# A change to a kernel

A Trainium2 kernel in raw Bass. Each change is traced through the code before it is run; then its result is given, and at the end why.

## The inputs

From the reference program:

~~~python
kernel_name = 'mk_vit_tower_postln_d1_tok_img1024_r4_ba3360'
~~~

The reference program's inputs, by name, type and shape:

~~~text
x: float32 [32, 3, 96, 96]
L0_tok_W: float32 [256, 768]
L0_tok_b: float32 [256]
L0_attn_bv_q: float32 [16, 16]
L0_attn_bv_k: float32 [16, 16]
L0_attn_bv_v: float32 [16, 16]
L0_ffn_gate_w: float32 [8, 256]
L0_ffn_gate_b: float32 [8]
L0_ffn_w1: float32 [8, 256, 352]
L0_ffn_b1: float32 [8, 352]
L0_ffn_w3: float32 [8, 256, 352]
L0_ffn_b3: float32 [8, 352]
L0_ffn_w2: float32 [8, 352, 256]
L0_ffn_b2: float32 [8, 256]
L0_ffn_sw1: float32 [256, 352]
L0_ffn_sb1: float32 [352]
L0_ffn_sw3: float32 [256, 352]
L0_ffn_sb3: float32 [352]
L0_ffn_sw2: float32 [352, 256]
L0_ffn_sb2: float32 [256]
~~~

## The kernel

This version passes the check below. Parts that the changes do not touch are left out, as marked.

~~~python
from contextlib import ExitStack
import concourse.bass as bass
from concourse import mybir
F32 = mybir.dt.float32
BF16 = mybir.dt.bfloat16
I32 = mybir.dt.int32
ALU = mybir.AluOpType
ACT = mybir.ActivationFunctionType
AX = mybir.AxisListType
P = 128
EPS = 1e-5
MASKED = -1e30
def vit_layer(nc, patches_T, tok_wT, tok_b, bq, bk, bv_row, gate_wT, gate_b,
              w1, b1, w3, b3, w2, b2, sw1, sw3, sb13_T, sw2, sb2, out):
    K_IN, TOK = patches_T.shape
    D = tok_wT.shape[1]
    IMG = 36
    KC = K_IN // P
    C = D // P
    NH, HD = 16, 16
    HPC = P // HD
    GROUPS = P // 32
    BH = 4
    E, _, HID = w1.shape
    SH = E
    NE = E + 1
    TT = 3 * IMG
    NA = -(-TOK // TT)
    LAST = TOK - (NA - 1) * TT
    CH = 3 * TT
    CHUNKS = [(s, min(CH, TOK - s)) for s in range(0, TOK, CH)]
    NT = TOK // P
    TOP = 2
    R = (TOP * TOK - E) // P + E
    H2 = 2 * HID
    GRP = 3
    GT = GRP * P
    HC = [(s, min(P, HID - s)) for s in range(0, HID, P)]
    NHC = len(HC)
    h1_dram = nc.dram_tensor("h1_rows", (TOK, D), F32).ap()
    y_dram = nc.dram_tensor("y_rows", (TOP * TOK + R * P, D), F32).ap()
    with ExitStack() as ctx:
        def sb(name, shape, dt=F32):
            return ctx.enter_context(nc.sbuf_tensor(name, shape, dt))
        def sem(name):
            return ctx.enter_context(nc.semaphore(name))
        ident = sb("ident", [P, P])
# ... lines 48 to 51 left out
        before = sb("before", [P, P], BF16)
# ... lines 53 to 55 left out
        part_f = sb("part_f", [P, 1])
# ... lines 57 to 60 left out
        iota_f = sb("iota_f", [P, P])
# ... lines 62 to 64 left out
        wT = sb("wT", [P, KC, D])
# ... lines 66 to 76 left out
        w2s = sb("w2s", [P, NHC, NE * D])
        hT_acc = sb("hT_acc", [P, C * TOK])
        hT = hT_acc[:, :].rearrange("p (c t) -> p c t", c=C)
        acc = hT_acc[:, :].rearrange("p (t d) -> p t d", t=NT)
        htok = sb("htok", [P, NA, D])
        resid = htok
        h1T = sb("h1T", [P, C, TOK])
# ... lines 84 to 86 left out
        hsT = gath[:, TOP * NT * D:TOP * NT * D + 2 * NHC * GT].rearrange("p (u m t) -> p u m t", u=2, m=NHC)
        yg = gath[:, 0:TOP * NT * D].rearrange("p (t k d) -> p t k d", t=NT, k=TOP)
        QN = C * HPC * TT
        AN = NH * TT
        VN = NH * 32
        BN = max(2 * (QN + AN + VN), E * H2 + NE * D)
# ... lines 93 to 105 left out
        stats2 = sb("stats2", [P, NT, 6])
        mv2 = sb("mv2", [P, NT, 2])
        var_eps2 = sb("var_eps2", [P, NT])
        rstd2 = sb("rstd2", [P, NT])
        route_at = [0]
        def route_f(n):
            route_at[0] += n
            return gath[:, route_at[0] - n:route_at[0]]
# ... lines 114 to 125 left out
        rw = sb("rw", [P, TOP, NT])
        tmp = sb("tmp", [P, TOP, NT, E])
# ... lines 128 to 138 left out
        hi_f = sb("hi_f", [P, TOP * NT])
        lo_f = sb("lo_f", [P, TOP * NT])
        in_tile = route_f(TOP * NT * R).rearrange("p (i r) -> p i r", r=R)
        at_pos = route_f(TOP * NT * P // 2).bitcast(BF16).rearrange("p (i q) -> p i q", q=P)
        ids = route_f(TOP * NT * 2 * R).bitcast(BF16).rearrange("p (i r) -> p i r", r=4 * R)
# ... lines 144 to 146 left out
        dest_f = sb("dest_f", [P, R])
        dest = sb("dest", [P, R], I32)
        cmp_e = route_f(R * E).rearrange("p (r e) -> p r e", e=E)
        eid_f = sb("eid_f", [P, R])
        eid_c = sb("eid_c", [P, R])
        eid = sb("eid", [P, R], I32)
        xT = sb("xT", [P, 2, C * P])
        work = sb("work", [P, 6 * HID])
        up1 = work[:, 0:HID]
        up3 = work[:, HID:2 * HID]
        gated = work[:, 2 * HID:4 * HID].rearrange("p (u n) -> p u n", u=2)
        hid = work[:, 4 * HID:6 * HID].rearrange("p (u n) -> p u n", u=2)
        sup1 = work[:, 0:2 * GT].rearrange("p (u t) -> p u t", u=2)
# ... lines 160 to 162 left out
        ps_lo = ctx.enter_context(nc.psum_tensor("ps_lo", [P, 4, 512], F32))
        ps_hi = ctx.enter_context(nc.psum_tensor("ps_hi", [P, 4, 512], F32))
# ... lines 165 to 183 left out
        zT_ready = sem("zT_ready")
# ... lines 185 to 192 left out
        h1T_ready = sem("h1T_ready")
        logits_done = sem("logits_done")
        shifted_ready = sem("shifted_ready")
        exp_done = sem("exp_done")
        sel_ready = sem("sel_ready")
        prefix_done = sem("prefix_done")
        onehot_ready = sem("onehot_ready")
        index_done = sem("index_done")
        eid_ready = sem("eid_ready")
        spare_ready = sem("spare_ready")
        idx_ready = sem("idx_ready")
        dest_ready = sem("dest_ready")
        xg_loaded = [sem(f"xg_loaded{i}") for i in range(2)]
        xtr_done = sem("xtr_done")
        xT_ready = sem("xT_ready")
# ... lines 208 to 210 left out
        sgated_ready = sem("sgated_ready")
# ... lines 212 to 217 left out
        hidT_ready = sem("hidT_ready")
        mm2_done = sem("mm2_done")
        y_ready = sem("y_ready")
        resid_ready = sem("resid_ready")
        y_stored = [sem(f"y_stored{i}") for i in range(2)]
        yg_loaded = [sem(f"yg_loaded{i}") for i in range(NT)]
        mix0_ready = sem("mix0_ready")
        mix_ready = sem("mix_ready")
        stats2_ready = sem("stats2_ready")
        mv2_ready = sem("mv2_ready")
        vareps2_ready = sem("vareps2_ready")
        rstd2_ready = sem("rstd2_ready")
        final_ready = sem("final_ready")
        out_stored = sem("out_stored")
        SF = 2 * GRP
        NS = NT + R
        BATCHES = [(0, NT - 3), (NT - 3, NT)]
        LOOP0 = 4
        LOOP1 = R - 1
        def shared_place(t):
            return t if t < SF else t + R
        def bank_pair(i):
            return (i + i // (2 * NHC)) % 2
        def small_inputs():
            return [(bias_d[:, :], tok_b), (qk[:, 0, :], bq), (qk[:, 1, :], bk),
                    (vrow[:, :], bv_row.partition_broadcast(P)),
                    (gwT[:, :, :], gate_wT.rearrange("(c p) e -> p c e", p=P)),
                    (gb[:, :], gate_b.partition_broadcast(P))]
        block = ctx.enter_context(nc.Block())
        @block.sync
        def _(sp):
            sp.dma_start(wT[:, :, :], tok_wT.rearrange("(k p) d -> p k d", p=P)).then_inc(wT_loaded, 16)
            for n, (s, m) in enumerate(CHUNKS):
                sp.dma_start(patch[:, :, s:s + m],
                             patches_T[:, s:s + m].rearrange("(k p) t -> p k t", p=P)).then_inc(patch_loaded[n], 16)
                if n == 0:
                    for dst, src in small_inputs():
                        sp.dma_start(dst, src).then_inc(small_loaded, 16)
            full_rows = (HID // P) * P
            sp.dma_start(sb13[:, :, :], sb13_T).then_inc(sbias_loaded, 16)
            for e, (a, c, d) in [(SH, (sw1, sw3, sw2))] + [(e, (w1[e], w3[e], w2[e])) for e in range(E)]:
                for i, w in enumerate((a, c)):
                    sp.dma_start(w13[:, :, e * H2 + i * HID:e * H2 + (i + 1) * HID],
                                 w.rearrange("(c p) n -> p c n", p=P)).then_inc(weights_loaded, 16)
                sp.dma_start(w2s[:, 0:HID // P, e * D:(e + 1) * D],
                             d[0:full_rows, :].rearrange("(c p) n -> p c n", p=P)).then_inc(weights_loaded, 16)
                sp.dma_start(w2s[0:HID - full_rows, NHC - 1, e * D:(e + 1) * D],
                             d[full_rows:HID, :]).then_inc(weights_loaded, 16)
            with sp.Fori(0, NA - 1) as t:
                sp.wait_ge(h1_ready, t + 1)
                sp.dma_start(h1_dram[bass.ds(t * TT, TT), :], htok[0:TT, bass.ds(t, 1), :]).then_inc(h1_stored, 16)
            sp.wait_ge(h1_ready, NA)
            sp.dma_start(h1_dram[(NA - 1) * TT:TOK, :], htok[0:LAST, NA - 1, :]).then_inc(h1_stored, 16)
            sp.wait_ge(av_done, NA)
            sp.dma_start(b2b[:, SH * D:(SH + 1) * D], sb2.partition_broadcast(P)).then_inc(sb2_loaded, 16)
            sp.wait_ge(h1_stored, 16 * NA)
            sp.wait_ge(h1tr_done, NA)
            sp.dma_start(resid[:, 0:NT, :], h1_dram.rearrange("(t p) d -> p t d", p=P)).then_inc(resid_loaded, 16)
            for i, b in enumerate((b1, b3)):
                sp.dma_start(b13[:, 0:E * H2].rearrange("p (e x) -> p e x", e=E)[:, :, i * HID:(i + 1) * HID],
                             b.partition_broadcast(P)).then_inc(rbias_loaded, 16)
            sp.dma_start(b2b[:, 0:E * D].rearrange("p (e x) -> p e x", e=E),
                         b2.partition_broadcast(P)).then_inc(rbias_loaded, 16)
            sp.wait_ge(y_stored[0], 16 * ((R + 1) // 2))
            sp.wait_ge(y_stored[1], 16 * (R // 2))
            for t in range(NT):
                sp.dma_start(yg[:, t, :, :], y_dram[TOP * t * P:TOP * (t + 1) * P, :].rearrange(
                    "(p k) d -> p k d", k=TOP)).then_inc(yg_loaded[t], 16)
            with sp.Fori(0, NT) as t:
                sp.wait_ge(final_ready, t + 1)
                sp.dma_start(out[bass.ds(t * P, P), :], acc[:, bass.ds(t, 1), :]).then_inc(out_stored, 16)
            sp.wait_ge(out_stored, 16 * NT)
        @block.gpsimd
        def _(pool):
            chain = [0]
            def link(ins):
                chain[0] += 1
                ins.then_inc(pool_chain, 1)
                pool.wait_ge(pool_chain, chain[0])
            nc.gpsimd.memset(half_neg[:, :], -0.5)
            nc.gpsimd.memset(eps[:, :], EPS)
# ... lines 299 to 318 left out
            link(nc.gpsimd.tensor_copy(part_f[:, :], part[:, :]))
            nc.gpsimd.memset(sel[:, NT, :], 0.0).then_inc(consts_ready, 1)
            def inverse_deviation(t, u, rows):
                pool.wait_ge(mv_ready, t + 1)
                nc.gpsimd.tensor_tensor(var_eps[0:rows, u, :], mv[0:rows, u, 1:2], eps[0:rows, :],
                                        ALU.add).then_inc(vareps_ready, 1)
                pool.wait_ge(vareps_ready, t + 1)
                nc.gpsimd.tensor_tensor(rstd[0:rows, u, :], var_eps[0:rows, u, :], half_neg[0:rows, :],
                                        ALU.pow).then_inc(rstd_ready, 1)
            nc.gpsimd.iota(idx[:, :], [[P, R]], base=TOP * TOK, channel_multiplier=1).then_inc(pool_chain, 1)
            pool.wait_ge(pool_chain, chain[0] + 1)
            nc.gpsimd.tensor_copy(spare[:, :], idx[:, :]).then_inc(spare_ready, 1)
            with pool.Fori(0, NA - 2, 2) as t:
                inverse_deviation(t, 0, TT)
                inverse_deviation(t + 1, 1, TT)
            inverse_deviation(NA - 1, 0, LAST)
            pool.wait_ge(sb2_loaded, 16)
            pool.wait_ge(resid_loaded, 16)
            for g in range(NT // GRP):
                r = resid[:, g * GRP:(g + 1) * GRP, :]
                nc.gpsimd.tensor_tensor(r, r, b2b[:, SH * D:(SH + 1) * D].unsqueeze(1).broadcast_to([P, GRP, D]),
                                        ALU.add).then_inc(resid_ready, 1)
            def gather(r):
                if r >= 2:
                    pool.wait_ge(xg_loaded[r % 2], 16 * (r // 2))
                    pool.wait_ge(xtr_done, r - 1)
                nc.gpsimd.indirect_dma_start(
                    out=xg[:, r % 2, :], out_offset=None, in_=h1_dram,
                    in_offset=bass.IndirectOffsetOnAxis(ap=idx[:, r:r + 1], axis=0),
                ).then_inc(xg_loaded[r % 2], 16)
            def scatter(r):
                pool.wait_ge(y_ready, SF + r + 1)
                nc.gpsimd.indirect_dma_start(
                    out=y_dram, out_offset=bass.IndirectOffsetOnAxis(ap=dest[:, r:r + 1], axis=0),
                    in_=yb[:, r % 2, :], in_offset=None,
                ).then_inc(y_stored[r % 2], 16)
            pool.wait_ge(h1_stored, 16 * NA)
            pool.wait_ge(idx_ready, 1)
            LAG = 5
            for r in range(R + LAG):
                if r < R:
                    gather(r)
                if r == LAG:
                    pool.wait_ge(dest_ready, 1)
                if r >= LAG:
                    scatter(r - LAG)
            for i, (a, b) in enumerate(BATCHES):
                pool.wait_ge(mv2_ready, b)
                nc.gpsimd.tensor_tensor(var_eps2[:, a:b], mv2[:, a:b, 1], eps[:, :].broadcast_to([P, b - a]),
                                        ALU.add).then_inc(vareps2_ready, 1)
                pool.wait_ge(vareps2_ready, i + 1)
                nc.gpsimd.tensor_tensor(rstd2[:, a:b], var_eps2[:, a:b], half_neg[:, :].broadcast_to([P, b - a]),
                                        ALU.pow).then_inc(rstd2_ready, 1)
        @block.scalar
        def _(act):
            act.wait_ge(small_loaded, 16 * len(small_inputs()))
            for n, (s, m) in enumerate(CHUNKS):
                for c in range(C):
                    act.wait_ge(embed_done, C * n + c + 1)
                    nc.scalar.activation(hT[:, c, s:s + m], ps_hi[:, (n % 2) * C + c, 0:m], ACT.Identity,
                                         bias=bias_d[:, c:c + 1]).then_inc(hT_ready, 1)
            def sigmoid(t, u, rows):
                act.wait_ge(scores_done, t + 1)
                if not isinstance(t, int) or t >= 2:
                    act.wait_ge(av_done, t - 1)
                nc.scalar.activation(
                    att[u][0:rows, :, 0:BH * rows], ps_lo[0:rows, :, 0:BH * rows],
                    ACT.Sigmoid).then_inc(sig_done, 1)
            def keep_h1T(t, rows):
                act.wait_ge(h1tr_done, t + 1)
                nc.scalar.activation(h1T[:, :, bass.ds(t * TT, rows)],
                                     ps_hi[:, 3, 0:C * rows].rearrange("p (c t) -> p c t", c=C),
                                     ACT.Copy).then_inc(h1T_ready, 1)
            sigmoid(0, 0, TT)
            sigmoid(1, 1, TT)
# ... lines 394 to 405 left out
            def shared_up1(i):
                rows, u, m = HC[i % NHC][1], bank_pair(i), i % NHC
                act.wait_ge(sup_done, i + 1)
                if i >= 2:
                    act.wait_ge(sgated_ready, i - 1)
                if i == 2 * NHC:
                    act.wait_ge(gated_ready, R)
                    act.wait_ge(hid_ready, R)
                nc.scalar.activation(sup1[0:rows, u, :], ps_lo[0:rows, 2 * u, 0:GT], ACT.Identity,
                                     bias=sb13[0:rows, 0, m:m + 1]).then_inc(sup1_ready, 1)
            def shared_silu(i):
                rows, u, g, m = HC[i % NHC][1], bank_pair(i), i // NHC, i % NHC
                act.wait_ge(sgated_ready, i + 1)
                if i == 2 * NHC:
                    act.wait_ge(mm2_done, GRP)
                nc.scalar.activation(hsT[0:rows, g % 2, m, :], sgated[0:rows, u, :],
                                     ACT.Silu).then_inc(shid_ready, 1)
            act.wait_ge(sbias_loaded, 16)
            shared_up1(0)
            keep_h1T(NA - 1, LAST)
            act.wait_ge(shifted_ready, 1)
            nc.scalar.activation(lex[:, :, :], lg[:, :, :], ACT.Exp).then_inc(exp_done, 1)
            shared_up1(1)
# ... lines 429 to 433 left out
            def keep_xT(r, u):
                act.wait_ge(xtr_done, r + 1)
                if not isinstance(r, int) or r >= 2:
                    act.wait_ge(mm1_done, r - 1)
                nc.scalar.activation(xT[:, u, :], ps_hi[:, 0, 0:C * P], ACT.Copy).then_inc(xT_ready, 1)
            def silu(r, u):
                act.wait_ge(gated_ready, r + 1)
                if not isinstance(r, int) or r >= 2:
                    act.wait_ge(htr_done, r - 1)
                nc.scalar.activation(hid[:, u, :], gated[:, u, :], ACT.Silu).then_inc(hid_ready, 1)
            def keep_hidT(r, u):
                act.wait_ge(htr_done, r + 1)
                if not isinstance(r, int) or r >= 2:
                    act.wait_ge(mm2_done, SF + r - 1)
                nc.scalar.activation(hidT[:, u, 0:NHC - 1, :], ps_hi[:, 1, 0:(NHC - 1) * P], ACT.Copy)
                rows = HC[-1][1]
                nc.scalar.activation(hidT[0:rows, u, NHC - 1, :], ps_hi[0:rows, 1, (NHC - 1) * P:NHC * P],
                                     ACT.Copy).then_inc(hidT_ready, 1)
            def step(r, u):
                if not isinstance(r, int) or r + 1 < R:
                    keep_xT(r + 1, 1 - u)
                if not isinstance(r, int) or r >= 1:
                    keep_hidT(r - 1, 1 - u)
                silu(r, u)
            keep_xT(0, 0)
            for r in range(LOOP0):
                step(r, r % 2)
            with act.Fori(LOOP0, LOOP1 - 1, 2) as r:
                step(r, 0)
                step(r + 1, 1)
            for r in range(LOOP1, R):
# ... lines 465 to 472 left out
        def _(dve):
            chain = [0]
            def link(ins):
                chain[0] += 1
                ins.then_inc(dve_chain, 1)
                dve.wait_ge(dve_chain, chain[0])
# ... lines 479 to 483 left out
            v.tensor_scalar(full[:, :], iota_f[:, 0:NT], float(P), None, ALU.mult)
            dve.wait_ge(small_loaded, 16 * len(small_inputs()))
            for i in range(2):
                v.tensor_scalar(sgn[:, i, :], qk[:, i, :], 0.0, None, ALU.is_gt)
# ... lines 488 to 496 left out
            def queries(t, u, rows):
                if not isinstance(t, int) or t >= 2:
                    dve.wait_ge(scores_done, t - 1)
                for c in range(C):
                    last = v.tensor_tensor(qx[u][:, c, :, 0:rows],
                                           hT[:, bass.ds(c, 1), bass.ds(t * TT, rows)].broadcast_to([P, HPC, rows]),
                                           sel_qk[:, c, :].unsqueeze(2).broadcast_to([P, HPC, rows]), ALU.mult)
                last.then_inc(q_ready, 1)
# ... lines 505 to 515 left out
            def residual(t, u, rows):
                dve.wait_ge(av_done, t + 1)
                if not isinstance(t, int) or t >= 2:
                    dve.wait_ge(ztr_done, t - 1)
                v.tensor_tensor(zT[:, u, 0:C * rows].rearrange("p (c t) -> p c t", c=C),
                                ps_hi[:, 0, 0:C * rows].rearrange("p (c t) -> p c t", c=C),
                                hT[:, :, bass.ds(t * TT, rows)], ALU.add).then_inc(zT_ready, 1)
            def moments(t, u, rows):
                dve.wait_ge(ztr_done, t + 1)
                v.bn_stats(stats[0:rows, u, :], ps_hi[0:rows, 1, 0:D]).then_inc(stats_ready, 1)
                dve.wait_ge(consts_ready, 1)
                dve.wait_ge(stats_ready, t + 1)
                v.bn_aggr(mv[0:rows, u, :], stats[0:rows, u, :]).then_inc(mv_ready, 1)
            def normalise(t, u, rows):
                dve.wait_ge(rstd_ready, t + 1)
                v.tensor_scalar(htok[0:rows, bass.ds(t, 1), :], ps_hi[0:rows, 1, 0:D],
                                mv[0:rows, u, 0:1], rstd[0:rows, u, :], ALU.subtract,
                                ALU.mult).then_inc(h1_ready, 1)
            def tile(t, u, rows, next_rows, after_rows=TT):
                if after_rows:
# ... lines 536 to 543 left out
            for i in range(2):
                link(v.memset(vt[i][:, :], 0.0))
            dve.wait_ge(hT_ready, C * len(CHUNKS))
            queries(0, 0, TT)
            queries(1, 1, TT)
# ... lines 549 to 572 left out
            def compare():
                other = biased[:, :, :].unsqueeze(2).broadcast_to([P, NT, E, E])
                own = biased[:, :, :].unsqueeze(3).broadcast_to([P, NT, E, E])
                v.tensor_tensor(pair_a[:, :, :, :], other, own, ALU.is_gt)
                link(v.tensor_tensor(pair_b[:, :, :, :], other, own, ALU.is_equal))
            def select():
# ... lines 579 to 581 left out
                link(v.tensor_reduce(rank[:, :, :], pair_a[:, :, :, :], AX.X, ALU.add))
                v.tensor_scalar(sel[:, 0:NT, :], rank[:, :, :], float(TOP), None, ALU.is_lt).then_inc(sel_ready, 1)
                for k in range(TOP):
                    last = v.tensor_scalar(hot[:, k, :, :], rank[:, :, :], float(k), None, ALU.is_equal)
                link(last)
                link(v.tensor_tensor(tmp[:, :, :, :], hot[:, :, :, :],
                                     probs[:, :, :].unsqueeze(1).broadcast_to([P, TOP, NT, E]), ALU.mult))
                link(v.tensor_reduce(rw[:, :, :], tmp[:, :, :, :], AX.X, ALU.add))
            def gate(r, u):
                e = dve.value_load(eid[0:1, bass.ds(r, 1)], min_val=0, max_val=E - 1)
                dve.wait_ge(mm1_done, r + 1)
                if not isinstance(r, int) or r >= 1:
                    dve.wait_ge(gated_ready, r)
                for i, (dst, done) in enumerate(((up1, up1_ready), (up3, up3_ready))):
                    v.tensor_tensor(dst, ps_lo[:, u * 2 + i, 0:HID], b13[:, bass.ds(e * H2 + i * HID, HID)],
                                    ALU.add).then_inc(done, 1)
                dve.wait_ge(up1_ready, r + 1)
                dve.wait_ge(up3_ready, r + 1)
                if isinstance(r, int) and r == 0:
                    dve.wait_ge(shid_ready, 2 * NHC)
                if not isinstance(r, int) or r >= 2:
                    dve.wait_ge(hid_ready, r - 1)
                v.tensor_tensor(gated[:, u, :], up1, up3, ALU.mult).then_inc(gated_ready, 1)
            def keep_y(r, u):
                dve.wait_ge(mm2_done, SF + r + 1)
                e = dve.value_load(eid[0:1, bass.ds(r, 1)], min_val=0, max_val=E - 1)
                if not isinstance(r, int) or r >= 2:
                    dve.wait_ge(y_stored[u], r // 2 * 16 if isinstance(r, int) else (r - u) * 8)
                v.tensor_tensor(yb[:, u, :], ps_hi[:, 3, 0:D], b2b[:, bass.ds(e * D, D)],
                                ALU.add).then_inc(y_ready, 1)
            def shared_gate(i):
                rows, u, m = HC[i % NHC][1], bank_pair(i), i % NHC
                dve.wait_ge(sup1_ready, i + 1)
                if i >= 2:
                    dve.wait_ge(shid_ready, i - 1)
                if i == 2 * NHC:
                    dve.wait_ge(hid_ready, R)
                    dve.wait_ge(htr_done, R)
                v.scalar_tensor_tensor(out=sgated[0:rows, u, :], in0=ps_lo[0:rows, 2 * u + 1, 0:GT],
                                       scalar=sb13[0:rows, 1, m:m + 1], in1=sup1[0:rows, u, :],
                                       op0=ALU.add, op1=ALU.mult).then_inc(sgated_ready, 1)
            def keep_shared(t):
                dve.wait_ge(mm2_done, shared_place(t) + 1)
                dve.wait_ge(resid_ready, t // GRP + 1)
                v.tensor_tensor(acc[:, t, :], ps_hi[:, 3, 0:D], resid[:, t, :], ALU.add).then_inc(y_ready, 1)
            def step(r, u):
                gate(r, u)
                if not isinstance(r, int) or r >= 2:
                    keep_y(r - 2, u)
            def find_slots():
                dve.wait_ge(prefix_done, 1)
                count = ps_hi[:, 2, NT * E:NT * E + E]
                link(v.tensor_tensor(cmp_n[:, :, :], count.unsqueeze(2).broadcast_to([P, E, NT]),
                                     full[:, :].unsqueeze(1).broadcast_to([P, E, NT]), ALU.is_gt))
                link(v.tensor_reduce(ntile[:, :], cmp_n[:, :, :], AX.X, ALU.add))
                link(v.tensor_tensor(cmp_c[:, :, :], ntile[:, :].unsqueeze(1).broadcast_to([P, E, E]),
                                     tri_i[:, :, :], ALU.mult))
                link(v.tensor_reduce(tstart[:, :], cmp_c[:, :, :], AX.X, ALU.add))
                link(v.tensor_tensor(tend[:, :], tstart[:, :], ntile[:, :], ALU.add))
                link(v.tensor_tensor(cmp_e[:, :, :], iota_f[:, 0:R].unsqueeze(2).broadcast_to([P, R, E]),
                                     tend[:, :].unsqueeze(1).broadcast_to([P, R, E]), ALU.is_ge))
                link(v.tensor_reduce(eid_f[:, :], cmp_e[:, :, :], AX.X, ALU.add))
                link(v.tensor_scalar(eid_c[:, :], eid_f[:, :], float(E - 1), None, ALU.min))
                v.tensor_copy(eid[:, :], eid_c[:, :]).then_inc(eid_ready, 1)
                link(v.tensor_scalar(tstart[:, :], tstart[:, :], float(P), None, ALU.mult))
                link(v.tensor_tensor(place[:, :, :], ps_hi[:, 2, 0:NT * E].rearrange("p (t e) -> p t e", e=E),
                                     tstart[:, :].unsqueeze(1).broadcast_to([P, NT, E]), ALU.add))
                link(v.tensor_tensor(tmp[:, :, :, :], hot[:, :, :, :],
                                     place[:, :, :].unsqueeze(1).broadcast_to([P, TOP, NT, E]), ALU.mult))
                link(v.tensor_reduce(slot_f[:, :, :], tmp[:, :, :, :], AX.X, ALU.add))
                link(v.tensor_copy(slot[:, :], slot_f[:, :, :].rearrange("p k t -> p (k t)")))
                v.tensor_scalar(slot_hi[:, :], slot[:, :], 7, None, ALU.arith_shift_right)
                link(v.tensor_scalar(slot_lo[:, :], slot[:, :], P - 1, None, ALU.bitwise_and))
                v.tensor_copy(hi_f[:, :], slot_hi[:, :])
                link(v.tensor_copy(lo_f[:, :], slot_lo[:, :]))
            def one_hots():
                n = TOP * NT
                v.tensor_tensor(at_pos[:, :, :], iota_f[:, :].unsqueeze(1).broadcast_to([P, n, P]),
                                lo_f[:, :].unsqueeze(2).broadcast_to([P, n, P]), ALU.is_equal)
                link(v.tensor_tensor(in_tile[:, :, :], iota_f[:, 0:R].unsqueeze(1).broadcast_to([P, n, R]),
                                     hi_f[:, :].unsqueeze(2).broadcast_to([P, n, R]), ALU.is_equal))
                v.tensor_scalar(ids[:, :, 0:R], in_tile[:, :, :], part_f[:, :], None, ALU.mult)
                v.tensor_copy(ids[:, :, 3 * R:4 * R], in_tile[:, :, :])
                v.memset(ids[:, 0:NT, 2 * R:3 * R], 0.0)
                v.tensor_copy(ids[:, NT:2 * NT, 2 * R:3 * R], in_tile[:, NT:2 * NT, :])
                for k in range(TOP):
                    last = v.tensor_tensor(ids[:, k * NT:(k + 1) * NT, R:2 * R], in_tile[:, k * NT:(k + 1) * NT, :],
                                           iota_f[:, 0:NT].unsqueeze(2).broadcast_to([P, NT, R]), ALU.mult)
                last.then_inc(onehot_ready, 1)
            def find_tokens():
                dve.wait_ge(index_done, 1)
                link(v.tensor_copy(idx_f[:, :], ps_hi[:, 2, 0:4 * R]))
                link(v.scalar_tensor_tensor(out=idx_f[:, 0:R], in0=idx_f[:, R:2 * R], scalar=float(P),
                                            in1=idx_f[:, 0:R], op0=ALU.mult, op1=ALU.add))
                dve.wait_ge(spare_ready, 1)
                v.tensor_copy(idx[:, :], idx_f[:, 0:R]).then_inc(idx_ready, 1)
            def find_rows():
                link(v.scalar_tensor_tensor(out=dest_f[:, :], in0=idx_f[:, 0:R], scalar=float(TOP),
                                            in1=idx_f[:, 2 * R:3 * R], op0=ALU.mult, op1=ALU.add))
                link(v.tensor_tensor(dest_f[:, :], dest_f[:, :], spare[:, :], ALU.subtract))
                link(v.tensor_tensor(dest_f[:, :], dest_f[:, :], idx_f[:, 3 * R:4 * R], ALU.mult))
                link(v.tensor_tensor(dest_f[:, :], dest_f[:, :], spare[:, :], ALU.add))
                v.tensor_copy(dest[:, :], dest_f[:, :]).then_inc(dest_ready, 1)
# ... lines 685 to 688 left out
            compare()
            shared_gate(2)
            select()
            shared_gate(3)
            find_slots()
            keep_shared(0)
            shared_gate(4)
            one_hots()
            keep_shared(1)
            shared_gate(5)
            keep_shared(2)
            find_tokens()
            keep_shared(3)
            find_rows()
            keep_shared(4)
            dve.wait_ge(eid_ready, 1)
# ... lines 705 to 713 left out
                step(r, r % 2)
            keep_y(R - 2, (R - 2) % 2)
            shared_gate(6)
            keep_y(R - 1, (R - 1) % 2)
            shared_gate(7)
            shared_gate(8)
            def combine(t):
                dve.wait_ge(yg_loaded[t], 16)
                dve.wait_ge(y_ready, shared_place(t) + 1)
                for k, done in enumerate((mix0_ready, mix_ready)):
                    v.scalar_tensor_tensor(out=acc[:, t, :], in0=yg[:, t, k, :], scalar=rw[:, k, t:t + 1],
                                           in1=acc[:, t, :], op0=ALU.mult, op1=ALU.add).then_inc(done, 1)
                    dve.wait_ge(done, t + 1)
                v.bn_stats(stats2[:, t, :], acc[:, t, :]).then_inc(stats2_ready, 1)
                dve.wait_ge(stats2_ready, t + 1)
                v.bn_aggr(mv2[:, t, :], stats2[:, t, :]).then_inc(mv2_ready, 1)
            def finish(i):
                dve.wait_ge(rstd2_ready, i + 1)
                for t in range(*BATCHES[i]):
                    v.tensor_scalar(acc[:, t, :], acc[:, t, :], mv2[:, t, 0:1], rstd2[:, t:t + 1],
                                    ALU.subtract, ALU.mult).then_inc(final_ready, 1)
            for t in range(NT - 3):
                combine(t)
                if t < GRP:
                    keep_shared(SF + t)
            for t in range(NT - 3, NT):
                combine(t)
                if t == NT - 3:
                    finish(0)
            finish(1)
        @block.tensor
        def _(pe):
            mm = nc.tensor.matmul
            pe.wait_ge(wT_loaded, 16)
            for n, (s, m) in enumerate(CHUNKS):
                pe.wait_ge(patch_loaded[n], 16)
                if n >= 2:
# ... lines 751 to 768 left out
            def to_tokens(t, rows):
                if t >= 1:
                    pe.wait_ge(v_ready, t)
                for c in range(C):
                    last = nc.tensor.transpose(ps_hi[0:rows, 2, c * P:(c + 1) * P], hT[:, c, bass.ds(t * TT, rows)],
                                               ident[:, :])
                last.then_inc(tr_done, 1)
            def attend(t, u, rows):
                pe.wait_ge(sig_done, t + 1)
                pe.wait_ge(v_ready, t + 1)
                if t >= 1:
                    pe.wait_ge(zT_ready, t)
                for c in range(C):
                    for j in range(2):
# ... lines 783 to 789 left out
            def z_transpose(t, u, rows):
                pe.wait_ge(zT_ready, t + 1)
                if t >= 1:
                    pe.wait_ge(h1_ready, t)
# ... lines 794 to 805 left out
            def logits(t):
                pe.wait_ge(h1T_ready, t + 1)
                lo, hi = t * TT // P, (TOK if t == NA - 1 else (t + 1) * TT) // P
                for k in range(lo, hi):
                    for c in range(C):
                        last = mm(ps_hi[:, 2, D + k * E:D + (k + 1) * E], h1T[:, c, k * P:(k + 1) * P], gwT[:, c, :],
                                  start=(c == 0), stop=(c == C - 1))
                if t == NA - 1:
                    last.then_inc(logits_done, 1)
            def x_transpose(r, u):
                pe.wait_ge(xg_loaded[u], 16 * (r // 2 + 1) if isinstance(r, int) else (r - u + 2) * 8)
                if not isinstance(r, int) or r >= 1:
                    pe.wait_ge(xT_ready, r)
                for c in range(C):
                    last = nc.tensor.transpose(ps_hi[:, 0, c * P:(c + 1) * P],
                                               xg[:, u, c * P:(c + 1) * P], ident[:, :])
                last.then_inc(xtr_done, 1)
            def up(r, u):
                e = pe.value_load(eid[0:1, bass.ds(r, 1)], min_val=0, max_val=E - 1)
                pe.wait_ge(xT_ready, r + 1)
                if isinstance(r, int) and r < 2:
                    pe.wait_ge(sgated_ready, 2 * NHC - 1 + r)
                else:
                    pe.wait_ge(gated_ready, r - 1)
# ... lines 830 to 834 left out
            def hid_transpose(r, u):
                pe.wait_ge(hid_ready, r + 1)
                if not isinstance(r, int) or r >= 1:
                    pe.wait_ge(hidT_ready, r)
                for j, (s, m) in enumerate(HC):
                    last = nc.tensor.transpose(ps_hi[0:m, 1, j * P:(j + 1) * P], hid[:, u, s:s + m], ident[:, :])
                last.then_inc(htr_done, 1)
            def down(r, u):
                e = pe.value_load(eid[0:1, bass.ds(r, 1)], min_val=0, max_val=E - 1)
                pe.wait_ge(hidT_ready, r + 1)
                pe.wait_ge(y_ready, SF + r)
                for j, (s, m) in enumerate(HC):
                    last = mm(ps_hi[:, 3, 0:D], hidT[0:m, u, j, :], w2s[0:m, j, bass.ds(e * D, D)],
                              start=(j == 0), stop=(j == NHC - 1))
                last.then_inc(mm2_done, 1)
            def step(r, u):
                up(r, u)
                if not isinstance(r, int) or r + 1 < R:
                    x_transpose(r + 1, 1 - u)
                if not isinstance(r, int) or r >= 1:
                    hid_transpose(r - 1, 1 - u)
                if not isinstance(r, int) or r >= 2:
                    down(r - 2, u)
            def shared_up(i):
                g, m, u = i // NHC, i % NHC, bank_pair(i)
                s, rows = HC[m]
                if i < 2:
                    pe.wait_ge(sig_done, NA)
                elif i == 2 * NHC:
                    pe.wait_ge(gated_ready, R - 1)
                elif i == 2 * NHC + 1:
                    pe.wait_ge(gated_ready, R)
                else:
                    pe.wait_ge(sgated_ready, i - 1)
                for j in range(2):
                    at = SH * H2 + j * HID + s
                    for c in range(C):
                        last = mm(ps_lo[0:rows, 2 * u + j, 0:GT], w13[:, c, at:at + rows],
                                  h1T[:, c, g * GT:(g + 1) * GT], start=(c == 0), stop=(c == C - 1))
                last.then_inc(sup_done, 1)
            def shared_down(t):
                g, x = t // GRP, t % GRP * P
                pe.wait_ge(shid_ready, NHC * (g + 1))
                if t == 0:
                    pe.wait_ge(h1T_ready, NA)
                else:
                    pe.wait_ge(y_ready, shared_place(t))
                for j, (s, m) in enumerate(HC):
                    last = mm(ps_hi[:, 3, 0:D], hsT[0:m, g % 2, j, x:x + P], w2s[0:m, j, SH * D:(SH + 1) * D],
                              start=(j == 0), stop=(j == NHC - 1))
                last.then_inc(mm2_done, 1)
            def prefix():
                pe.wait_ge(sel_ready, 1)
                mm(ps_hi[:, 2, 0:(NT + 1) * E], before[:, :], sel[:, :, :], start=True, stop=False)
                for t in range(NT):
                    last = mm(ps_hi[:, 2, (t + 1) * E:(NT + 1) * E].rearrange("p (t e) -> p t e", e=E), ones_bf[:, :],
                              sel[:, t, :].unsqueeze(1).broadcast_to([P, NT - t, E]), start=False, stop=(t == NT - 1))
                last.then_inc(prefix_done, 1)
            def slot_tokens():
                pe.wait_ge(onehot_ready, 1)
                for i in range(TOP * NT):
                    last = mm(ps_hi[:, 2, 0:4 * R], at_pos[:, i, :], ids[:, i, :], start=(i == 0),
                              stop=(i == TOP * NT - 1))
                last.then_inc(index_done, 1)
            pe.wait_ge(consts_ready, 1)
            pe.wait_ge(hT_ready, C * len(CHUNKS))
            rows = [TT] * (NA - 1) + [LAST]
            scores(0, TT)
# ... lines 903 to 947 left out
                step(r + 1, 1)
            for r in range(LOOP1, R):
                step(r, r % 2)
            shared_up(2 * NHC)
            hid_transpose(R - 1, (R - 1) % 2)
            down(R - 2, (R - 2) % 2)
            shared_up(2 * NHC + 1)
            down(R - 1, (R - 1) % 2)
            shared_up(2 * NHC + 2)
            for t in range(SF, NT):
                shared_down(t)
_IN = ["patches_T", "tok_wT", "tok_b", "bq", "bk", "bv_row", "gate_wT", "gate_b", "w1", "b1", "w3", "b3",
       "w2", "b2", "sw1", "sw3", "sb13_T", "sw2", "sb2"]
def kernel(**inputs):
    import numpy as np
    import concourse.bacc as bacc
    from concourse.bass_utils import run_bass_kernel_spmd
    a = {n.replace("L0_", ""): np.asarray(x) for n, x in inputs.items()}
    B, C, H, W = a["x"].shape
    PS = 16
    h, w = H // PS, W // PS
    D = a["tok_W"].shape[0]
    laid = {
        "patches_T": a["x"].reshape(B, C, h, PS, w, PS).transpose(1, 3, 5, 0, 2, 4).reshape(C * PS * PS, B * h * w),
        "tok_wT": a["tok_W"].T,
        "tok_b": a["tok_b"].reshape(D // P, P).T,
        "bq": a["attn_bv_q"].reshape(D // P, P).T,
        "bk": a["attn_bv_k"].reshape(D // P, P).T,
        "bv_row": a["attn_bv_v"].reshape(D),
        "gate_wT": a["ffn_gate_w"].T,
        "sb13_T": np.stack([np.pad(a["ffn_" + n], (0, -len(a["ffn_" + n]) % P)).reshape(-1, P).T
                            for n in ("sb1", "sb3")], axis=1),
        **{n: a["ffn_" + n] for n in _IN[7:] if n != "sb13_T"},
    }
    nc = bacc.Bacc("TRN2", target_bir_lowering=False, num_devices=1)
    arrays, args = {}, []
    for n in _IN:
        x = np.ascontiguousarray(laid[n])
        arrays[f"in_{n}"] = x
        args.append(nc.dram_tensor(f"in_{n}", x.shape, mybir.dt.from_np(x.dtype), kind="ExternalInput").ap())
    out = nc.dram_tensor("out", (B * h * w, D), F32, kind="ExternalOutput").ap()
    vit_layer(nc, *args, out)
    r = run_bass_kernel_spmd(nc, [arrays], core_ids=[0])
    return r.results[0]["out"].reshape(B, h * w, D)
~~~

## The check

Each version is built for the chip and then run in the instruction-level simulator with its race detector on. The run must end, and the outputs must be finite and agree with the reference within bounds. A version can fail by a data race, a semaphore race, a deadlock, NaN or inf, wrong values, a read of memory that it has not written, or a refusal by the build. The simulator fills memory that was never written with NaN and refuses most reads of bytes that still belong to an earlier tile. The race detector takes semaphore waits and drains, with what follows from them, as order. Queue order serves between TensorE's matmuls and transposes, except in the row-tile case below; on another engine it does not order a compute instruction's write after an earlier compute instruction's read, whatever the distance. It also counts as data races, when nothing orders them, two engines on one PSUM bank and 32-partition quadrant, reads included; two matmuls from different row tiles of one tiling mode into one bank and quadrant; and two Pool instructions in which different Q7 cores both read or both write the same 16 partitions, the cores being counted from each operand's start partition. A wait on an engine's compute instruction covers its earlier compute instructions. Most reads of SBUF or PSUM bytes last written under another tensor's name are refused, padding included.

## Change 1, to the kernel above

~~~diff
--- before.py
+++ after.py
@@ -150,6 +150,8 @@
         eid_f = sb("eid_f", [P, R])
         eid_c = sb("eid_c", [P, R])
         eid = sb("eid", [P, R], I32)
+        diag = [wT[:, :, :].rearrange("p k d -> p (k d)").rearrange("p (t k q) -> p t k q", t=6, k=TOP),
+                h1T[:, 0, 0:(NT - 6) * TOP * P].rearrange("p (t k q) -> p t k q", t=NT - 6, k=TOP)]
         xT = sb("xT", [P, 2, C * P])
         work = sb("work", [P, 6 * HID])
         up1 = work[:, 0:HID]
@@ -196,7 +198,11 @@
         exp_done = sem("exp_done")
         sel_ready = sem("sel_ready")
         prefix_done = sem("prefix_done")
-        onehot_ready = sem("onehot_ready")
+        in_tile_ready = sem("in_tile_ready")
+        ids_ready = sem("ids_ready")
+        at_pos_ready = sem("at_pos_ready")
+        rw_ready = sem("rw_ready")
+        diag_ready = sem("diag_ready")
         index_done = sem("index_done")
         eid_ready = sem("eid_ready")
         spare_ready = sem("spare_ready")
@@ -221,8 +227,7 @@
         resid_ready = sem("resid_ready")
         y_stored = [sem(f"y_stored{i}") for i in range(2)]
         yg_loaded = [sem(f"yg_loaded{i}") for i in range(NT)]
-        mix0_ready = sem("mix0_ready")
-        mix_ready = sem("mix_ready")
+        sum_done = sem("sum_done")
         stats2_ready = sem("stats2_ready")
         mv2_ready = sem("mv2_ready")
         vareps2_ready = sem("vareps2_ready")
@@ -231,13 +236,18 @@
         out_stored = sem("out_stored")
         SF = 2 * GRP
         NS = NT + R
-        BATCHES = [(0, NT - 3), (NT - 3, NT)]
+        BATCHES = [(t, t + GRP) for t in range(0, NT, GRP)]
         LOOP0 = 4
         LOOP1 = R - 1
         def shared_place(t):
             return t if t < SF else t + R
         def bank_pair(i):
             return (i + i // (2 * NHC)) % 2
+        def y_bank(t):
+            return ps_hi[:, 0 if t % 2 == 1 and t != SF - 1 else 3, 0:D]
+        def sum_bank(t):
+            return ([ps_hi[:, i, 0:D] for i in (2, 1)] + [ps_lo[:, i, 0:D] for i in range(4)] +
+                    [ps_hi[:, i, 0:D] for i in (0, 3)])[t % 8]
         def small_inputs():
             return [(bias_d[:, :], tok_b), (qk[:, 0, :], bq), (qk[:, 1, :], bk),
                     (vrow[:, :], bv_row.partition_broadcast(P)),
@@ -283,10 +293,11 @@
             for t in range(NT):
                 sp.dma_start(yg[:, t, :, :], y_dram[TOP * t * P:TOP * (t + 1) * P, :].rearrange(
                     "(p k) d -> p k d", k=TOP)).then_inc(yg_loaded[t], 16)
-            with sp.Fori(0, NT) as t:
-                sp.wait_ge(final_ready, t + 1)
-                sp.dma_start(out[bass.ds(t * P, P), :], acc[:, bass.ds(t, 1), :]).then_inc(out_stored, 16)
-            sp.wait_ge(out_stored, 16 * NT)
+            for a, b in BATCHES:
+                sp.wait_ge(final_ready, b)
+                sp.dma_start(out[a * P:b * P, :].rearrange("(t p) d -> p t d", p=P),
+                             acc[:, a:b, :]).then_inc(out_stored, 16)
+            sp.wait_ge(out_stored, 16 * len(BATCHES))
         @block.gpsimd
         def _(pool):
             chain = [0]
@@ -352,6 +363,15 @@
                     out=y_dram, out_offset=bass.IndirectOffsetOnAxis(ap=dest[:, r:r + 1], axis=0),
                     in_=yb[:, r % 2, :], in_offset=None,
                 ).then_inc(y_stored[r % 2], 16)
+            nc.gpsimd.memset(ids[:, 0:NT, 2 * R:3 * R], 0.0)
+            pool.wait_ge(in_tile_ready, 1)
+            nc.gpsimd.tensor_tensor(ids[:, :, 0:R], in_tile[:, :, :],
+                                    part_f[:, :].unsqueeze(1).broadcast_to([P, TOP * NT, R]), ALU.mult)
+            for k in range(TOP):
+                nc.gpsimd.tensor_tensor(ids[:, k * NT:(k + 1) * NT, R:2 * R], in_tile[:, k * NT:(k + 1) * NT, :],
+                                        iota_f[:, 0:NT].unsqueeze(2).broadcast_to([P, NT, R]), ALU.mult)
+            nc.gpsimd.tensor_copy(ids[:, NT:2 * NT, 2 * R:3 * R], in_tile[:, NT:2 * NT, :])
+            nc.gpsimd.tensor_copy(ids[:, :, 3 * R:4 * R], in_tile[:, :, :]).then_inc(ids_ready, 1)
             pool.wait_ge(h1_stored, 16 * NA)
             pool.wait_ge(idx_ready, 1)
             LAG = 5
@@ -455,6 +475,11 @@
                 if not isinstance(r, int) or r >= 1:
                     keep_hidT(r - 1, 1 - u)
                 silu(r, u)
+            act.wait_ge(rw_ready, 1)
+            for t in range(NT):
+                for k in range(TOP):
+                    nc.scalar.activation(diag[t // 6][:, t % 6, k, :], ident[:, :], ACT.Copy,
+                                         scale=rw[:, k, t:t + 1]).then_inc(diag_ready, 1)
             keep_xT(0, 0)
             for r in range(LOOP0):
                 step(r, r % 2)
@@ -586,7 +611,7 @@
                 link(last)
                 link(v.tensor_tensor(tmp[:, :, :, :], hot[:, :, :, :],
                                      probs[:, :, :].unsqueeze(1).broadcast_to([P, TOP, NT, E]), ALU.mult))
-                link(v.tensor_reduce(rw[:, :, :], tmp[:, :, :, :], AX.X, ALU.add))
+                v.tensor_reduce(rw[:, :, :], tmp[:, :, :, :], AX.X, ALU.add).then_inc(rw_ready, 1)
             def gate(r, u):
                 e = dve.value_load(eid[0:1, bass.ds(r, 1)], min_val=0, max_val=E - 1)
                 dve.wait_ge(mm1_done, r + 1)
@@ -623,7 +648,7 @@
             def keep_shared(t):
                 dve.wait_ge(mm2_done, shared_place(t) + 1)
                 dve.wait_ge(resid_ready, t // GRP + 1)
-                v.tensor_tensor(acc[:, t, :], ps_hi[:, 3, 0:D], resid[:, t, :], ALU.add).then_inc(y_ready, 1)
+                v.tensor_tensor(acc[:, t, :], y_bank(t), resid[:, t, :], ALU.add).then_inc(y_ready, 1)
             def step(r, u):
                 gate(r, u)
                 if not isinstance(r, int) or r >= 2:
@@ -643,6 +668,8 @@
                 link(v.tensor_reduce(eid_f[:, :], cmp_e[:, :, :], AX.X, ALU.add))
                 link(v.tensor_scalar(eid_c[:, :], eid_f[:, :], float(E - 1), None, ALU.min))
                 v.tensor_copy(eid[:, :], eid_c[:, :]).then_inc(eid_ready, 1)
+            def token_slots():
+                dve.wait_ge(rw_ready, 1)
                 link(v.tensor_scalar(tstart[:, :], tstart[:, :], float(P), None, ALU.mult))
                 link(v.tensor_tensor(place[:, :, :], ps_hi[:, 2, 0:NT * E].rearrange("p (t e) -> p t e", e=E),
                                      tstart[:, :].unsqueeze(1).broadcast_to([P, NT, E]), ALU.add))
@@ -654,20 +681,16 @@
                 link(v.tensor_scalar(slot_lo[:, :], slot[:, :], P - 1, None, ALU.bitwise_and))
                 v.tensor_copy(hi_f[:, :], slot_hi[:, :])
                 link(v.tensor_copy(lo_f[:, :], slot_lo[:, :]))
-            def one_hots():
-                n = TOP * NT
-                v.tensor_tensor(at_pos[:, :, :], iota_f[:, :].unsqueeze(1).broadcast_to([P, n, P]),
-                                lo_f[:, :].unsqueeze(2).broadcast_to([P, n, P]), ALU.is_equal)
-                link(v.tensor_tensor(in_tile[:, :, :], iota_f[:, 0:R].unsqueeze(1).broadcast_to([P, n, R]),
-                                     hi_f[:, :].unsqueeze(2).broadcast_to([P, n, R]), ALU.is_equal))
-                v.tensor_scalar(ids[:, :, 0:R], in_tile[:, :, :], part_f[:, :], None, ALU.mult)
-                v.tensor_copy(ids[:, :, 3 * R:4 * R], in_tile[:, :, :])
-                v.memset(ids[:, 0:NT, 2 * R:3 * R], 0.0)
-                v.tensor_copy(ids[:, NT:2 * NT, 2 * R:3 * R], in_tile[:, NT:2 * NT, :])
-                for k in range(TOP):
-                    last = v.tensor_tensor(ids[:, k * NT:(k + 1) * NT, R:2 * R], in_tile[:, k * NT:(k + 1) * NT, :],
-                                           iota_f[:, 0:NT].unsqueeze(2).broadcast_to([P, NT, R]), ALU.mult)
-                last.then_inc(onehot_ready, 1)
+                v.tensor_tensor(in_tile[:, :, :], iota_f[:, 0:R].unsqueeze(1).broadcast_to([P, TOP * NT, R]),
+                                hi_f[:, :].unsqueeze(2).broadcast_to([P, TOP * NT, R]),
+                                ALU.is_equal).then_inc(in_tile_ready, 1)
+            def positions(k):
+                last = v.tensor_tensor(at_pos[:, k * NT:(k + 1) * NT, :],
+                                       iota_f[:, :].unsqueeze(1).broadcast_to([P, NT, P]),
+                                       lo_f[:, k * NT:(k + 1) * NT].unsqueeze(2).broadcast_to([P, NT, P]),
+                                       ALU.is_equal)
+                if k == TOP - 1:
+                    last.then_inc(at_pos_ready, 1)
             def find_tokens():
                 dve.wait_ge(index_done, 1)
                 link(v.tensor_copy(idx_f[:, :], ps_hi[:, 2, 0:4 * R]))
@@ -692,9 +715,11 @@
             shared_gate(3)
             find_slots()
             keep_shared(0)
+            token_slots()
             shared_gate(4)
-            one_hots()
+            positions(0)
             keep_shared(1)
+            positions(1)
             shared_gate(5)
             keep_shared(2)
             find_tokens()
@@ -717,30 +742,26 @@
             keep_y(R - 1, (R - 1) % 2)
             shared_gate(7)
             shared_gate(8)
-            def combine(t):
-                dve.wait_ge(yg_loaded[t], 16)
-                dve.wait_ge(y_ready, shared_place(t) + 1)
-                for k, done in enumerate((mix0_ready, mix_ready)):
-                    v.scalar_tensor_tensor(out=acc[:, t, :], in0=yg[:, t, k, :], scalar=rw[:, k, t:t + 1],
-                                           in1=acc[:, t, :], op0=ALU.mult, op1=ALU.add).then_inc(done, 1)
-                    dve.wait_ge(done, t + 1)
-                v.bn_stats(stats2[:, t, :], acc[:, t, :]).then_inc(stats2_ready, 1)
+            for t in range(SF, NT):
+                keep_shared(t)
+            def moments2(t):
+                dve.wait_ge(sum_done, t + 1)
+                v.bn_stats(stats2[:, t, :], sum_bank(t)).then_inc(stats2_ready, 1)
                 dve.wait_ge(stats2_ready, t + 1)
                 v.bn_aggr(mv2[:, t, :], stats2[:, t, :]).then_inc(mv2_ready, 1)
             def finish(i):
                 dve.wait_ge(rstd2_ready, i + 1)
                 for t in range(*BATCHES[i]):
-                    v.tensor_scalar(acc[:, t, :], acc[:, t, :], mv2[:, t, 0:1], rstd2[:, t:t + 1],
+                    v.tensor_scalar(acc[:, t, :], sum_bank(t), mv2[:, t, 0:1], rstd2[:, t:t + 1],
                                     ALU.subtract, ALU.mult).then_inc(final_ready, 1)
-            for t in range(NT - 3):
-                combine(t)
-                if t < GRP:
-                    keep_shared(SF + t)
-            for t in range(NT - 3, NT):
-                combine(t)
-                if t == NT - 3:
-                    finish(0)
+            for t in range(5):
+                moments2(t)
+            finish(0)
+            for t in range(5, 8):
+                moments2(t)
             finish(1)
+            moments2(8)
+            finish(2)
         @block.tensor
         def _(pe):
             mm = nc.tensor.matmul
@@ -813,6 +834,8 @@
                 if t == NA - 1:
                     last.then_inc(logits_done, 1)
             def x_transpose(r, u):
+                if isinstance(r, int) and r == 0:
+                    pe.wait_ge(y_ready, SF - 2)
                 pe.wait_ge(xg_loaded[u], 16 * (r // 2 + 1) if isinstance(r, int) else (r - u + 2) * 8)
                 if not isinstance(r, int) or r >= 1:
                     pe.wait_ge(xT_ready, r)
@@ -877,10 +900,17 @@
                 pe.wait_ge(shid_ready, NHC * (g + 1))
                 if t == 0:
                     pe.wait_ge(h1T_ready, NA)
+                elif t == 1:
+                    pe.wait_ge(zT_ready, NA)
+                elif t in (SF, SF + 1):
+                    pe.wait_ge(xT_ready, R)
+                    pe.wait_ge(y_ready, SF + R)
+                elif t == SF - 1:
+                    pe.wait_ge(y_ready, shared_place(t))
                 else:
-                    pe.wait_ge(y_ready, shared_place(t))
+                    pe.wait_ge(y_ready, shared_place(t) - 1)
                 for j, (s, m) in enumerate(HC):
-                    last = mm(ps_hi[:, 3, 0:D], hsT[0:m, g % 2, j, x:x + P], w2s[0:m, j, SH * D:(SH + 1) * D],
+                    last = mm(y_bank(t), hsT[0:m, g % 2, j, x:x + P], w2s[0:m, j, SH * D:(SH + 1) * D],
                               start=(j == 0), stop=(j == NHC - 1))
                 last.then_inc(mm2_done, 1)
             def prefix():
@@ -891,7 +921,8 @@
                               sel[:, t, :].unsqueeze(1).broadcast_to([P, NT - t, E]), start=False, stop=(t == NT - 1))
                 last.then_inc(prefix_done, 1)
             def slot_tokens():
-                pe.wait_ge(onehot_ready, 1)
+                pe.wait_ge(at_pos_ready, 1)
+                pe.wait_ge(ids_ready, 1)
                 for i in range(TOP * NT):
                     last = mm(ps_hi[:, 2, 0:4 * R], at_pos[:, i, :], ids[:, i, :], start=(i == 0),
                               stop=(i == TOP * NT - 1))
@@ -951,11 +982,40 @@
             shared_up(2 * NHC)
             hid_transpose(R - 1, (R - 1) % 2)
             down(R - 2, (R - 2) % 2)
+            down(R - 1, (R - 1) % 2)
             shared_up(2 * NHC + 1)
-            down(R - 1, (R - 1) % 2)
             shared_up(2 * NHC + 2)
-            for t in range(SF, NT):
-                shared_down(t)
+            def begin_sum(t):
+                pe.wait_ge(y_ready, shared_place(t) + 1)
+                if t == 8:
+                    pe.wait_ge(final_ready, 1)
+                elif t == 2:
+                    pe.wait_ge(sgated_ready, 3 * NHC - 1)
+                elif t == 4:
+                    pe.wait_ge(sgated_ready, 3 * NHC)
+                mm(sum_bank(t), ident[:, :], acc[:, t, :], start=True, stop=False)
+            def end_sum(t):
+                pe.wait_ge(yg_loaded[t], 16)
+                for k in range(TOP):
+                    last = mm(sum_bank(t), diag[t // 6][:, t % 6, k, :], yg[:, t, k, :], start=False,
+                              stop=(k == TOP - 1))
+                last.then_inc(sum_done, 1)
+            pe.wait_ge(diag_ready, TOP * NT)
+            begin_sum(0)
+            begin_sum(1)
+            shared_down(SF)
+            begin_sum(2)
+            begin_sum(3)
+            shared_down(SF + 1)
+            begin_sum(4)
+            begin_sum(5)
+            shared_down(SF + 2)
+            begin_sum(6)
+            begin_sum(7)
+            for t in range(8):
+                end_sum(t)
+            begin_sum(8)
+            end_sum(8)
 _IN = ["patches_T", "tok_wT", "tok_b", "bq", "bk", "bv_row", "gate_wT", "gate_b", "w1", "b1", "w3", "b3",
        "w2", "b2", "sw1", "sw3", "sb13_T", "sw2", "sb2"]
 def kernel(**inputs):
~~~

### Trace

1. The diff, in its own order.
- `diag`: two views, over `wT` (6 tiles) and over `h1T[:, 0, 0:768]` (3 tiles).
- Semaphores: `onehot_ready`, `mix0_ready` and `mix_ready` go. `in_tile_ready`, `ids_ready`, `at_pos_ready`, `rw_ready`, `diag_ready` and `sum_done` come.
- `BATCHES` becomes three groups of 3. `y_bank` and `sum_bank` name PSUM banks.
- SP stores `out` in three DMAs.
- Pool now fills `ids`.
- ACT writes 18 scaled identities into `diag`.
- DVE: `rw` signals, `find_slots` splits off `token_slots`, `positions(k)` writes `at_pos`, `keep_shared` reads `y_bank(t)`, and `combine` becomes `moments2`.
- PE: a wait in `x_transpose(0)`, new waits in `shared_down`, `down(R - 1)` moved ahead of `shared_up(2 * NHC + 1)`, then `begin_sum` and `end_sum`.

2. Sizes. Nine tiles (`moments2(8)` is the last) give NT=9 and TOK=1152. `shared_gate(8)` as the last gate gives NHC=3. SF=6. With C=2, D=256. K_IN=768 gives KC=6, so `wT` has 6*256=1536 columns per partition, equal to 6*2*128. `diag[1]` takes 3*2*128=768 of 1152 columns. No SBUF tensor is added.

3. Can `diag` overwrite live bytes? Embed matmuls read `wT`, and ACT has passed `embed_done` for every chunk. `shared_up(0..5)` reads `h1T` columns 0:768. DVE's `gate(0)` needs `shid_ready` 6 while ACT's `silu(0)` needs `gated_ready` 1, so all six silus must sit in ACT's left-out lines before `keep_xT(0, 0)`, each behind its `sup_done`. The last group reads columns 768:1152, which are disjoint. PE reads `diag` after `pe.wait_ge(diag_ready, TOP * NT)`, which is 18 against 18 increments. This closes.

4. Routing on DVE. The reduce into `rw` is no longer linked. Its input `tmp` is next overwritten in `token_slots`, which begins with `dve.wait_ge(rw_ready, 1)`. `lo_f` is linked and the `hi_f` copy before it is covered. `positions(1)` signals after both halves of `at_pos`.

5. `ids` on Pool. The operands are all in SBUF, and the column ranges 0:R, R:2R, 2R:3R and 3R:4R are disjoint. The memset covers rows 0:NT and the copy NT:2NT. `in_tile` is waited for through `in_tile_ready`. `part_f` was linked. `slot_tokens` waits for both halves, `at_pos_ready` and `ids_ready`. Would Pool stall DVE? `keep_shared(0)` needs `resid_ready`, which Pool gives before it reaches this block, so there is no cycle there. PE's placement of `slot_tokens` against `shared_down(1)` is left out, and it would matter because `at_pos_ready` now follows `keep_shared(1)`. It is not decided here.

6. First six `shared_down` calls. `y_bank` gives banks 3,0,3,0,3,3 for t=0..5. t=1 waits for `zT_ready` NA, the last read of bank 0. t=2 waits for `y_ready` 1 (`keep_shared(0)`), t=3 for 2, t=4 for 3, t=5 for 5. Each matches the previous reader of its bank. `x_transpose(0)` waits for `y_ready` 4, that is `keep_shared(3)`, the last reader of bank 0. These close.

7. Tail on PE. `down(R - 1)` waits for `hidT_ready` R and `y_ready` SF+R-1. The ACT lines that give the former are partly left out, so its order against `shared_up1(7)` cannot be read. `shared_up(7)` takes lo banks 0 and 1 after `gated_ready` R, and `shared_up(8)` takes lo 2 and 3 after `sgated_ready` 7.

8. Early sums. `sum_bank` for t=0..7 is hi2, hi1, lo0, lo1, lo2, lo3, hi0, hi3. hi2 was last read by `find_tokens`, long ordered through the gathers. hi1 was read by `keep_hidT`, ordered by `hidT_ready` R. lo0 and lo1 wait for `sgated_ready` 8, lo2 and lo3 for 9, which is after both ACT's and DVE's reads of those pairs. These close.

9. Last three `shared_down` calls. t=6 writes bank 3 after `y_ready` R+6, with `keep_y(R - 1)` done. t=7 writes bank 0 after `xT_ready` R. t=8 writes bank 3 after `y_ready` shared_place(8)-1 = R+7, so `keep_shared(6)` is done. The `y_ready` values on DVE are R+7 after `keep_shared(6)`, R+8 after `keep_shared(7)` and R+9 after `keep_shared(8)`.

10. Does `begin_sum(6)` find hi bank 0 free? Its output is `ps_hi[:, 0, 0:D]`. Its wait is `pe.wait_ge(y_ready, shared_place(t) + 1)` = 6+R+1 = R+7. The bank holds `shared_down(7)`'s result, because `y_bank(7)` has 7 odd and not 5. DVE reads it in `keep_shared(7)`, whose increment makes R+8. PE's preceding waits are R+7 in `shared_down(8)`, `sgated_ready` 9 and `y_ready` 5 and 6 in `begin_sum(4)` and `begin_sum(5)`. None reaches R+8. The `start=True` matmul of acc tile 6 is therefore unordered with DVE's read of bank 0.

11. `begin_sum(7)` writes hi bank 3 after 7+R+1 = R+8. That bank holds `shared_down(8)`'s output, which `keep_shared(8)` reads before R+9. `mm2_done` only lets that DVE read start, and nothing holds PE back until it ends. This is a second unordered pair of the same kind. The Trainium skill's PSUM page says that a TensorE write and a VectorE read on one bank and quadrant at once are a collision, and that the hardware does not arbitrate.

12. Remaining places. `begin_sum(8)` reuses hi2 after `final_ready` 1, and `finish(0)`'s first instruction is the reader of hi2, with `moments2(0)` before it. `end_sum` waits for `yg_loaded[t]`. `finish(i)` overwrites `acc` only after `sum_done`, which follows PE's read of it. The Pool batches wait for `mv2_ready` 3, 6 and 9, and DVE has issued 5, 8 and 9 moments before `finish` 0, 1 and 2, so there is no cycle. The SP store waits for `final_ready` 3, 6 and 9 and ends on 48.

13. Weighing. The left-out orders in steps 5 and 7 could hide a deadlock, but no printed line shows one. Steps 10 and 11 rest wholly on printed lines and hold on every schedule: PE's wait counts the tile whose `acc` it reads, not the tile still sitting in the bank it writes. The forecast is a data race on PSUM banks 0 and 3 of `ps_hi` between PE's `begin_sum(6)` and `begin_sum(7)` and DVE's `keep_shared(7)` and `keep_shared(8)`.

Verdict before the run: it fails with a data race (chance of passing: 4 in 100).

### Result

The version failed with a data race.

~~~text
PsumBankConflict: PSUM bank conflict (core 0): DVE READ(ps_hi) and the earlier PE WRITE(ps_hi) both use PSUM bank 4, partitions 0-31, and nothing orders them: the earlier instruction is PE instruction #794 and engine DVE is only synchronized with PE instructions through #788.
Prior Instruction I-2725 :  PE Matmult wait:S[y_ready]>=32 out=[dt.float32@ps_hi_set:[[2048, 128], [1, 256]]] in=[dt.float32@hT_acc_set+1536:[[2304, 128], [1, 256]], dt.float32@ident_set:[[128, 128], [1, 128]]] start_tensor_calc=True stop_tensor_calc=False tile_size=(128, 128) tile_position=(0, 0) 
Current Instruction I-1403 : DVE TensorTensor wait:S[resid_ready]>=3 out=[dt.float32@hT_acc_set+1792:[[2304, 128], [1, 256]]] in=[dt.float32@ps_hi_set:[[2048, 128], [1, 256]], dt.float32@htok_set+1792:[[2816, 128], [1, 256]]] op=AluOpType.add  update:S[y_ready]++1
~~~

## Trying a fix

Step 10 found this fault. The PE Matmult with `S[y_ready]>=32` is `begin_sum(6)` with R = 25; the DVE read is `keep_shared(7)`, output offset 1792 = 7*256, PSUM bank 4 being `ps_hi` bank 0. Step 11's pair has the same slip and needs R+9.

~~~diff
--- before.py
+++ after.py
@@ -987,5 +987,5 @@
             shared_up(2 * NHC + 2)
             def begin_sum(t):
-                pe.wait_ge(y_ready, shared_place(t) + 1)
+                pe.wait_ge(y_ready, shared_place(t) + (2 if t in (SF, SF + 1) else 1))
                 if t == 8:
                     pe.wait_ge(final_ready, 1)
~~~

`begin_sum(6)` now waits for 33, after `keep_shared(7)`, and `begin_sum(7)` for 34, after `keep_shared(8)`. The total of `y_ready` is 6+25+3 = 34, and all three late `shared_down` calls stand earlier on PE, so neither wait can deadlock. The run already reached these sums, so the left-out lines are a smaller risk. What remains is a hidden fault in the untested end, in `end_sum`, `moments2` or the final stores; the printed waits there close. Chance of passing: 90 in 100.

The patched version passed the check.

The run confirms that the two later counts end the failure; no run tested either alone, and the patched version was not run on a chip. The patch cures the fault and gives up the overlap of these sums with the DVE reads. "The run already reached these sums": the message shows `begin_sum(6)`, not `begin_sum(7)`.

## Why change 1 failed

The deciding rule, in the check and on the Trainium skill's PSUM page, is that two engines on one PSUM bank and quadrant must be ordered. Before the change `combine` worked in SBUF only, and every `shared_down` after t=0 waited for `y_ready` at `shared_place(t)`, past the previous reader of bank 3. The page measures wrong read data in such collisions. A chip would be exposed to harm too; not run.

The trace in hindsight. Step 10 decided it, and the run's message names its pair. Step 11's second fault is not in the message; it follows from the same arithmetic, a wait of 33 against the 34 needed, and the patched version raises that wait too. The open doubts of steps 5 and 7, and part of step 3, rested on left-out lines: the placement of `slot_tokens` and of ACT's steps. The passing run shows no deadlock or race from those orders in the simulator.

To carry over. When a new PSUM write reuses a bank, check that its own wait, or an earlier wait with what follows from it, orders the write after the last reader on another engine of that bank and quadrant, and not only after what makes its SBUF input ready.
